# A change to a kernel

A Trainium2 kernel in raw Bass for eight cores. Each change is traced through the code before it is run; then its result is given, and at the end why.

## The inputs

From the reference program:

~~~python
kernel_name = 'mk_sandwich_d2_jaxref_1024_851b07'
~~~

The reference program's inputs, by name, type and shape, before any split over the cores:

~~~text
L0_attn_x: float32 [16, 2048, 1024]
L0_attn_wq_w: float32 [1024, 1024]
L0_attn_wq_b: float32 [1024]
L0_attn_wk_w: float32 [1024, 1024]
L0_attn_wk_b: float32 [1024]
L0_attn_wv_w: float32 [1024, 1024]
L0_attn_wv_b: float32 [1024]
L0_attn_wo_w: float32 [1024, 1024]
L0_attn_wo_b: float32 [1024]
L0_ffn_W_r: float32 [1024, 1024]
L0_ffn_W_k: float32 [1024, 1024]
L0_ffn_W_v: float32 [1024, 1024]
L0_ffn_mu_r: float32 [1024]
L0_ffn_mu_k: float32 [1024]
L1_attn_Wqkv: float32 [3072, 1024]
L1_attn_Wout: float32 [1024, 1024]
L1_ffn_w_gate: int32 [3072, 1024]
L1_ffn_w_up: int32 [3072, 1024]
L1_ffn_w_down: int32 [1024, 3072]
~~~

## The kernel

This version passes the check below. Parts that the changes do not touch are left out, as marked.

~~~python
import numpy as np
import ml_dtypes
from contextlib import ExitStack
import concourse.bass as bass
import concourse.mybir as mybir
from concourse.bass_utils import run_bass_kernel_spmd
F32 = mybir.dt.float32
BF16 = mybir.dt.bfloat16
I32 = mybir.dt.int32
ALU = mybir.AluOpType
AF = mybir.ActivationFunctionType
AX = mybir.AxisListType.X
NCORES = 8
D = 1024
SEQLEN = 2048
TOK = 4096
STRIPE = 512
NSTRIPE = TOK // STRIPE
TPS = 4
NCH = D // 128
H = 16
DH = 64
BS = 256
HID = 3072
EPS = 1e-5
class Sems:
    def __init__(self, nc, stack, tag):
        self.nc, self.stack, self.tag = nc, stack, tag
    def new(self, name):
        return self.stack.enter_context(self.nc.semaphore(f"{self.tag}_{name}"))
class Map:
    def __init__(self, nc, offset, end):
        self.nc, self.at, self.end = nc, offset, end
    def __call__(self, name, shape, dtype):
        size = shape[1] * (4 if dtype == F32 else 2)
        t = self.nc.alloc_sbuf_tensor_at(name, shape, dtype, offset=self.at)
        self.at += -(-size // 32) * 32
        assert self.at <= self.end, (name, self.at, self.end)
        return t[:]
class Stream:
    NXL, NXN, NXT = 2, 4, 2
    def __init__(self, nc, stack, sb):
        def new(name):
            return stack.enter_context(nc.semaphore(name))
        self.s_xl = [new(f"x_loaded{i}") for i in range(self.NXL)]
        self.s_xt = [new(f"x_again{i}") for i in range(self.NXT)]
        self.s_st = [new(f"stored{i}") for i in range(self.NXT)]
        self.s_mvi, self.s_lni = new("in_mean_var"), new("in_params")
        self.s_xn, self.s_T = new("xn"), new("dma_transposed")
        self.s_mvo, self.s_lno = new("out_mean_var"), new("out_params")
        self.s_ap = new("out_added")
        self.s_ident = new("ident_loaded")
        self.s_end = {e: new(f"end_{e}") for e in ("pe", "act", "dve", "pool", "sp")}
        self.ident = sb("c_ident", [128, 128], BF16)
        self.xl = [sb(f"c_xl{i}", [128, D], F32) for i in range(self.NXL)]
        self.xn = [sb(f"c_xn{i}", [128, D], BF16) for i in range(self.NXN)]
        self.xt = [sb(f"c_xt{i}", [128, D], F32) for i in range(self.NXT)]
        self.sti = sb("c_sti", [128, 48], F32)
        self.mvi = sb("c_mvi", [128, 8], F32)
        self.rsi = sb("c_rsi", [128, 4], F32)
        self.nbi = sb("c_nbi", [128, 4], F32)
        self.sto = sb("c_sto", [128, 48], F32)
        self.mvo = sb("c_mvo", [128, 8], F32)
        self.rso = sb("c_rso", [128, 4], F32)
        self.nbo = sb("c_nbo", [128, 4], F32)
        self.ve = sb("c_ve", [128, 1], F32)
        self.mhalf = sb("c_mhalf", [128, 1], F32)
    def wait_ended(self, e, me, k):
        for name in ("pe", "act", "dve", "pool", "sp"):
            if name != me:
                e.wait_ge(self.s_end[name], k)
    def leave(self, e, me):
        e.drain().then_inc(self.s_end[me], 1)
class Flow:
    def __init__(self, nc, stack, tag, st, cd, x_in, x_out, k, eps_out=EPS):
        self.tag, self.cd, self.k, self.st = tag, cd, k, st
        self.x_in, self.x_out, self.eps_out = x_in, x_out, eps_out
        self.N0 = 4 * NSTRIPE * k
        self.ident = st.ident
        self.sems = Sems(nc, stack, tag)
        self.s_T, self.s_lno, self.s_ap = st.s_T, st.s_lno, st.s_ap
        self.nbo, self.rso = st.nbo, st.rso
        self.next = None
    def in_pass(self, n):
        return n < 4 * NSTRIPE or self.next is not None
    def rows(self, n):
        if n >= 4 * NSTRIPE:
            n, x = n - 4 * NSTRIPE, self.x_out
        else:
            x = self.x_in
        return x[n * 128:(n + 1) * 128, :]
    def sp_x(self, e, n):
        st, g = self.st, self.N0 + n
        if g >= st.NXL:
            e.wait_ge(st.s_xn, g - st.NXL + 1)
        b = g - 4 * NSTRIPE
        if b >= 0:
            e.wait_ge(st.s_st[b % st.NXT], 16 * (b // st.NXT + 1))
        e.dma_start(st.xl[g % st.NXL], self.rows(n)).then_inc(
            st.s_xl[g % st.NXL], 16)
    def dve_stats_in(self, e, n):
        st, g = self.st, self.N0 + n
        q, x = g % 4, st.xl[g % st.NXL]
        e.wait_ge(st.s_xl[g % st.NXL], 16 * (g // st.NXL + 1))
        for hh in range(2):
            e.bn_stats(st.sti[:, q * 12 + hh * 6:q * 12 + hh * 6 + 6],
                       x[:, hh * 512:hh * 512 + 512])
        if g >= 4:
            e.wait_ge(st.s_lni, g - 3)
        e.drain()
        e.bn_aggr(st.mvi[:, 2 * q:2 * q + 2],
                  st.sti[:, q * 12:q * 12 + 12]).then_inc(st.s_mvi, 1)
    def pool_params(self, e, mv, rs, nb, q, eps):
        st = self.st
        e.tensor_scalar(st.ve, mv[:, 2 * q + 1:2 * q + 2], eps, None, ALU.add)
        e.drain()
        e.tensor_tensor(rs[:, q:q + 1], st.ve, st.mhalf, ALU.pow)
        e.drain()
        return e.tensor_scalar(nb[:, q:q + 1], mv[:, 2 * q:2 * q + 1],
                               rs[:, q:q + 1], -1.0, ALU.mult, ALU.mult)
    def pool_params_in(self, e, n):
        st, g = self.st, self.N0 + n
        e.wait_ge(st.s_mvi, g + 1)
        if g >= 4:
            e.wait_ge(st.s_xn, g - 3)
        self.pool_params(e, st.mvi, st.rsi, st.nbi, g % 4, EPS).then_inc(st.s_lni, 1)
    def act_xn(self, e, n):
        st, g = self.st, self.N0 + n
        q = g % 4
        e.wait_ge(st.s_lni, g + 1)
        if n >= 4:
            e.wait_ge(st.s_T, 16 * (self.tr_x(n - 4) + 1))
        e.activation(st.xn[g % st.NXN], st.xl[g % st.NXL], AF.Identity,
                     bias=st.nbi[:, q:q + 1],
                     scale=st.rsi[:, q:q + 1]).then_inc(st.s_xn, 1)
    def x_cols(self, n):
        if n >= 4 * NSTRIPE:
            return self.next.own_cols(n - 4 * NSTRIPE)
        return self.own_cols(n)
    def sp_tr(self, e, i, dst, src):
        if i >= 1:
            e.wait_ge(self.s_T, 16 * i)
        e.dma_start_transpose(dst, src).then_inc(self.s_T, 16)
    def sp_tr_x(self, e, n):
        st, g = self.st, self.N0 + n
        e.wait_ge(st.s_xn, g + 1)
        if n % 4 == 0:
            self.sp_wait_xnT(e, n // 4)
        self.sp_tr(e, self.tr_x(n), self.x_cols(n), st.xn[g % st.NXN])
    def sp_x_again(self, e, n):
        st, g = self.st, self.N0 + n
        r = g % st.NXT
        if g >= st.NXT:
            e.wait_ge(st.s_st[r], 16 * (g // st.NXT))
        e.dma_start(st.xt[r], self.rows(n)).then_inc(st.s_xt[r], 16)
    def dve_stats_out(self, e, n, half, src):
        q = n % 4
        e.bn_stats(self.st.sto[:, q * 12 + half * 6:q * 12 + half * 6 + 6], src)
    def dve_aggr_out(self, e, n):
        st, g = self.st, self.N0 + n
        q = g % 4
        if g >= 4:
            e.wait_ge(st.s_lno, g - 3)
        e.drain()
        e.bn_aggr(st.mvo[:, 2 * q:2 * q + 2],
                  st.sto[:, q * 12:q * 12 + 12]).then_inc(st.s_mvo, 1)
    def pool_params_out(self, e, n):
        st, g = self.st, self.N0 + n
        e.wait_ge(st.s_mvo, g + 1)
        self.pool_params(e, st.mvo, st.rso, st.nbo, g % 4,
                         self.eps_out).then_inc(st.s_lno, 1)
    def dve_add(self, e, n, halves):
        st, g = self.st, self.N0 + n
        q, xt = g % 4, st.xt[g % st.NXT]
        e.wait_ge(st.s_xt[g % st.NXT], 16 * (g // st.NXT + 1))
        e.wait_ge(st.s_lno, g + 1)
        e.tensor_scalar(xt, xt, st.nbo[:, q:q + 1], None, ALU.add)
        e.drain()
        for half in range(2):
            h = xt[:, half * 512:half * 512 + 512]
            e.scalar_tensor_tensor(h, halves[half], st.rso[:, q:q + 1], h,
                                   ALU.mult, ALU.add).then_inc(st.s_ap, 1)
    def act_norm(self, e, n):
        g, o = self.N0 + n, self.outb[n % 2]
        q = g % 4
        e.wait_ge(self.s_lno, g + 1)
        e.activation(o, o, AF.Identity, bias=self.nbo[:, q:q + 1],
                     scale=self.rso[:, q:q + 1]).then_inc(self.s_nrm, 1)
    def dve_final(self, e, n):
        st, g = self.st, self.N0 + n
        xt = st.xt[g % st.NXT]
        e.wait_ge(st.s_xt[g % st.NXT], 16 * (g // st.NXT + 1))
        e.wait_ge(self.s_nrm, n + 1)
        e.tensor_tensor(xt, xt, self.outb[n % 2], ALU.add).then_inc(st.s_ap, 2)
    def pool_store(self, e, n):
        st, g = self.st, self.N0 + n
        r = g % st.NXT
        e.wait_ge(st.s_ap, 2 * g + 2)
        e.dma_start(self.rows_out(n), st.xt[r]).then_inc(st.s_st[r], 16)
    def rows_out(self, n):
        return self.x_out[n * 128:(n + 1) * 128, :]
    @staticmethod
    def pool_load(e, sbuf, dram, cols, sem):
        e.dma_start(sbuf, dram.rearrange("(c p) h -> p c h", p=128)[:, :, cols]
                    ).then_inc(sem, 16)
class L0Attn(Flow):
    def __init__(self, nc, stack, sb, ps, st, cd, x_in, x_out, k):
        P = "p1"
        self.wq = sb(P + "_wq", [128, NCH * D], BF16)
        self.wk = sb(P + "_wk", [128, NCH * D], BF16)
        self.wv = sb(P + "_wv", [128, NCH * D], BF16)
        self.wo = sb(P + "_wo", [128, NCH * D], BF16)
        self.bq = sb(P + "_bq", [128, NCH], F32)
        self.bk = sb(P + "_bk", [128, NCH], F32)
        self.bvb = sb(P + "_bvb", [128, D], BF16)
        self.bob = sb(P + "_bob", [128, D], BF16)
        self.mask4 = sb(P + "_mask4", [128, 512], BF16)
        super().__init__(nc, stack, P, st, cd, x_in, x_out, k)
        self.xnT = sb(P + "_xnT", [128, NCH * 512], BF16)
        self.qf = sb(P + "_qf", [128, NCH * 512], BF16)
        self.kf = sb(P + "_kf", [128, TPS * D], BF16)
        self.vst = sb(P + "_vst", [128, TPS * D], BF16)
        self.ktm = sb(P + "_ktm", [128, TPS * D], BF16)
        self.sT = [sb(P + f"_sT{i}", [128, 2048], BF16) for i in range(2)]
        self.stb = [sb(P + f"_stb{i}", [128, 512], BF16) for i in range(2)]
        self.ofm = [sb(P + f"_ofm{i}", [128, D], BF16) for i in range(2)]
        self.outb = [sb(P + f"_out{i}", [128, D], F32) for i in range(2)]
        self.pj = [ps(P + f"_pj{i}", [128, 512], F32) for i in range(5)]
        self.po = [ps(P + f"_po{i}", [128, 512], F32) for i in range(2)]
        self.pst = ps(P + "_pst", [128, 512], F32)
        n = self.sems.new
        self.s_b, self.s_bb = n("bias"), [n("bias_v"), n("bias_o")]
        self.s_w = [n(f"w{i}") for i in range(8)]
        self.s_kmm, self.s_qmm, self.s_vmm = n("kmm"), n("qmm"), n("vmm")
        self.s_kf, self.s_qf, self.s_vf = n("kf"), n("qf"), n("vf")
        self.s_smm, self.s_msk = n("scores"), n("masked")
        self.s_omm, self.s_dmm = n("omm"), n("state_mm")
        self.s_scp, self.s_oev = n("state_bf16"), n("ofm")
        self.s_wmm, self.s_wf, self.s_nrm = n("wmm"), n("wf"), n("out_normed")
        self.ring = []
    def tr_k(self, s, t):
        return 4 + 8 * s + t
    def tr_x(self, n):
        return n if n < 4 else 8 * (n // 4) + n % 4
    def own_cols(self, n):
        t = n % 4
        return self.xnT.rearrange("p (c w) -> p c w", c=NCH)[
            :, :, t * 128:t * 128 + 128]
    def sp_wait_xnT(self, e, u):
        if u >= 1:
            e.wait_ge(self.s_vmm, 8 * u)
    def sp_tr_k(self, e, s, t):
        e.wait_ge(self.s_kf, 8 * s + 8)
        if s >= 1:
            e.wait_ge(self.s_dmm, 4 * s)
        self.sp_tr(e, self.tr_k(s, t),
                   self.ktm[:, t * D:(t + 1) * D].rearrange(
                       "p (c w) -> p c w", c=NCH),
                   self.kf[:, t * D:(t + 1) * D])
    def sp(self, e):
        cd = self.cd
        for t in range(2):
            self.sp_x(e, t)
        e.dma_start(self.bk, cd["l0a_bk"]).then_inc(self.s_b, 16)
        e.wait_ge(self.s_b, 16)
        e.dma_start(self.bq, cd["l0a_bq"]).then_inc(self.s_b, 16)
        e.wait_ge(self.s_b, 32)
        e.dma_start(self.mask4, cd["l0mask4"]).then_inc(self.s_b, 16)
        for t in range(TPS):
            self.sp_tr_x(e, t)
            if t < 2:
                self.sp_x(e, t + 2)
        for s in range(NSTRIPE):
            n = 4 * s
            self.sp_x(e, n + 4)
            self.sp_x(e, n + 5)
            if s >= 1:
                self.sp_x_again(e, n - 1)
            for t in range(TPS):
                self.sp_tr_k(e, s, t)
            self.sp_x(e, n + 6)
            self.sp_x(e, n + 7)
            for t in range(TPS):
                self.sp_tr_x(e, n + 4 + t)
                if t < 3:
                    self.sp_x_again(e, n + t)
        self.sp_x_again(e, 4 * NSTRIPE - 1)
    def pool_weight(self, e, i):
        w, d = ((self.wk, "l0a_wkT"), (self.wq, "l0a_wqT"),
                (self.wv, "l0a_wvT"), (self.wo, "l0a_woT"))[i // 2]
        cols = slice((i % 2) * 512, (i % 2) * 512 + 512)
        self.pool_load(e, w.rearrange("p (c h) -> p c h", c=NCH)[:, :, cols],
                       self.cd[d], cols, self.s_w[i])
    def pool(self, e):
        e.memset(self.st.mhalf, -0.5)
        self.pool_weight(e, 0)
        self.pool_weight(e, 1)
        for t in range(TPS):
            self.pool_params_in(e, t)
        for i in range(2, 6):
            self.pool_weight(e, i)
        e.dma_start(self.bvb, self.cd["l0a_bvb"]).then_inc(self.s_bb[0], 16)
        self.pool_weight(e, 6)
        self.pool_weight(e, 7)
        e.dma_start(self.bob, self.cd["l0a_bob"]).then_inc(self.s_bb[1], 16)
        for s in range(NSTRIPE):
            n = 4 * s
# ... lines 308 to 325 left out
    def take(self, e):
        g = len(self.ring)
        if g >= 5:
            sem, value = self.ring[g - 5]
            e.wait_ge(sem, value)
        return self.pj[g % 5]
    def pe_feat(self, e, s, co, w, sem, rel):
        bank = self.take(e)
        for c in range(NCH):
            ins = e.matmul(bank, w[:, c * D + co * 128:c * D + co * 128 + 128],
                           self.xnT[:, c * 512:(c + 1) * 512],
                           start=(c == 0), stop=(c == NCH - 1))
        ins.then_inc(sem, 1)
        self.ring.append((rel, 8 * s + co + 1))
    def pe_v(self, e, s, k):
        t, eh = k // 2, k % 2
        if s == 0 and k < 2:
            e.wait_ge(self.s_w[4 + eh], 16)
        bank = self.take(e)
        for c in range(NCH):
            ins = e.matmul(bank, self.xnT[:, c * 512 + t * 128:c * 512 + t * 128 + 128],
                           self.wv[:, c * D + eh * 512:c * D + eh * 512 + 512],
                           start=(c == 0), stop=(c == NCH - 1))
        ins.then_inc(self.s_vmm, 1)
        self.ring.append((self.s_vf, 8 * s + k + 1))
# ... lines 351 to 418 left out
    def pe_w(self, e, n):
        for eh in range(2):
            if n == 0:
                e.wait_ge(self.s_w[6 + eh], 16)
            bank = self.take(e)
            e.wait_ge(self.s_oev, 2 * n + 2)
            for c in range(NCH):
                ins = e.matmul(bank, self.ofm[n % 2][:, c * 128:(c + 1) * 128],
                               self.wo[:, c * D + eh * 512:c * D + eh * 512 + 512],
                               start=(c == 0), stop=(c == NCH - 1))
            ins.then_inc(self.s_wmm, 1)
            self.ring.append((self.s_wf, 2 * n + eh + 1))
# ... lines 431 to 462 left out
    def group_bank(self, s, kind, k):
        w, first = (2, 46 + 48 * (s - 1)) if s >= 1 else (0, 0)
        if kind == "k":
            g = first + k + (w if k >= 2 else 0)
        elif kind == "q":
            g = first + 8 + w + k
        elif kind == "v":
            g = first + w + (16, 16, 16, 16, 20, 20, 24, 24)[k] + k
        elif kind == "s":
            t, q = k // 4, k % 4
            g = first + w + (20, 26, 32, 38)[t] + q
        else:
            t, eh = k // 2, k % 2
            if t == 3:
                g = 46 + 48 * s + (2 if s + 1 < NSTRIPE else 0) + eh
            else:
                g = first + w + (36, 42, 44)[t] + eh
        return self.pj[g % 5]
    def act_k(self, e, s, co):
        e.wait_ge(self.s_kmm, 8 * s + co + 1)
        if s >= 1 and co == 0:
            e.wait_ge(self.s_T, 16 * (self.tr_k(s - 1, 3) + 1))
        if s == 0 and co == 0:
            e.wait_ge(self.s_b, 48)
        e.activation(
            self.kf.rearrange("p (t c w) -> p t c w", t=TPS, c=NCH)[:, :, co, :],
            self.group_bank(s, "k", co).rearrange("p (t w) -> p t w", t=TPS),
            AF.Identity, bias=self.bk[:, co:co + 1]).then_inc(self.s_kf, 1)
    def act_q(self, e, s, co):
        e.wait_ge(self.s_qmm, 8 * s + co + 1)
        e.activation(self.qf[:, co * 512:(co + 1) * 512],
                     self.group_bank(s, "q", co), AF.Identity,
                     bias=self.bq[:, co:co + 1]).then_inc(self.s_qf, 1)
    def act_state(self, e, n):
        e.wait_ge(self.s_dmm, n + 1)
        e.activation(self.stb[n % 2], self.pst, AF.Copy).then_inc(self.s_scp, 1)
    def act_o(self, e, n):
        for half in range(2):
            e.wait_ge(self.s_omm, 2 * n + half + 1)
            if n >= 2 and half == 0:
                e.wait_ge(self.s_wmm, 2 * n - 2)
            e.activation(self.ofm[n % 2][:, half * 512:half * 512 + 512],
                         self.po[half], AF.Copy).then_inc(self.s_oev, 1)
# ... lines 506 to 527 left out
    def dve_v(self, e, s, k):
        t, eh = k // 2, k % 2
        e.wait_ge(self.s_vmm, 8 * s + k + 1)
        if s == 0 and k == 0:
            e.wait_ge(self.s_bb[0], 16)
        e.tensor_tensor(self.vst[:, t * D + eh * 512:t * D + eh * 512 + 512],
                        self.group_bank(s, "v", k),
                        self.bvb[:, eh * 512:eh * 512 + 512],
                        ALU.add).then_inc(self.s_vf, 1)
    def dve_mask(self, e, n):
        for q in range(4):
            e.wait_ge(self.s_smm, 4 * n + q + 1)
            e.tensor_tensor(self.sT[n % 2][:, q * 512:(q + 1) * 512],
                            self.group_bank(n // 4, "s", 4 * (n % 4) + q),
                            self.mask4, ALU.mult).then_inc(self.s_msk, 1)
    def dve_w(self, e, n):
        o = self.outb[n % 2]
        if n == 0:
            e.wait_ge(self.s_bb[1], 16)
        e.drain()
        for eh in range(2):
            h = slice(eh * 512, eh * 512 + 512)
            e.wait_ge(self.s_wmm, 2 * n + eh + 1)
            e.tensor_tensor(o[:, h], self.group_bank(n // 4, "w", 2 * (n % 4) + eh),
                            self.bob[:, h], ALU.add).then_inc(self.s_wf, 1)
        e.drain()
        for eh in range(2):
            self.dve_stats_out(e, n, eh, o[:, eh * 512:eh * 512 + 512])
        self.dve_aggr_out(e, n)
    def pe_psum_read(self, e):
        e.wait_ge(self.s_wf, 8 * NSTRIPE)
        e.wait_ge(self.s_scp, 4 * NSTRIPE)
# ... lines 560 to 589 left out
class L0Ffn(Flow):
    W, OFF = 528, 16
    def __init__(self, nc, stack, sb, ps, st, cd, x_in, x_out, k):
        P = "p2"
# ... lines 594 to 597 left out
        self.muk = sb(P + "_muk", [128, NCH], F32)
        super().__init__(nc, stack, P, st, cd, x_in, x_out, k)
        self.xnT = [sb(P + f"_xnT{i}", [128, NCH * self.W], BF16) for i in range(2)]
        self.xr = sb(P + "_xr", [128, NCH * 512], BF16)
# ... lines 602 to 605 left out
        self.kact = sb(P + "_kact", [128, NCH * 512], BF16)
        self.outb = [sb(P + f"_out{i}", [128, D], F32) for i in range(2)]
        self.pj = [ps(P + f"_pj{i}", [128, 512], F32) for i in range(8)]
        n = self.sems.new
        self.s_mu = n("mu")
        self.s_w = [n(f"w{i}") for i in range(6)]
# ... lines 612 to 614 left out
        self.s_krel, self.s_ksq = n("krelu"), n("kact")
        self.s_rs, self.s_out, self.s_nrm = n("r"), n("out"), n("out_normed")
    def x3(self, u):
        return self.xnT[u % 2].rearrange("p (c w) -> p c w", c=NCH)
    @staticmethod
    def tr_x(n):
        return 64 + n
    def own_cols(self, n):
        o = self.OFF + (n % 4) * 128
        return self.x3(n // 4)[:, :, o:o + 128]
    def sp_wait_xnT(self, e, u):
        if u >= 2:
            e.wait_ge(self.s_xr, u - 1)
            e.wait_ge(self.s_carry, u)
    def sp(self, e):
        self.st.wait_ended(e, "sp", self.k)
        e.dma_start(self.mur, self.cd["l0f_mur"]).then_inc(self.s_mu, 16)
        e.wait_ge(self.s_mu, 16)
        e.dma_start(self.muk, self.cd["l0f_muk"]).then_inc(self.s_mu, 16)
        self.sp_x(e, 4)
        self.sp_x(e, 5)
        for s in range(NSTRIPE):
            n = 4 * s
            for t in range(TPS):
                self.sp_tr_x(e, n + 4 + t)
                if t < 2:
                    self.sp_x(e, n + 6 + t)
                elif s + 1 < NSTRIPE:
                    self.sp_x(e, n + 6 + t)
                if t >= 1:
                    self.sp_x_again(e, n + t - 1)
            self.sp_x_again(e, n + 3)
    def pool_weight(self, e, i):
        w, d = ((self.wk, "l0f_wkT"), (self.wr, "l0f_wrT"),
                (self.wv, "l0f_wvT"))[i // 2]
        cols = slice((i % 2) * 512, (i % 2) * 512 + 512)
        self.pool_load(e, w.rearrange("p (c h) -> p c h", c=NCH)[:, :, cols],
                       self.cd[d], cols, self.s_w[i])
    def pool_square(self, e, s, co):
        i = 8 * s + co
        e.wait_ge(self.s_krel, i + 1)
        if s >= 1 and co == 0:
            e.wait_ge(self.s_vmm, 8 * s)
        k = self.krelu[i % 2]
        e.tensor_tensor(self.kact[:, co * 512:(co + 1) * 512], k, k,
                        ALU.mult).then_inc(self.s_ksq, 1)
    def pool(self, e):
        self.st.wait_ended(e, "pool", self.k)
# ... lines 663 to 679 left out
    def g_k(s, co):
        return 24 * s + co
    @staticmethod
    def g_r(s, t, eh):
        return 24 * s + 8 + 4 * t + eh
    @staticmethod
    def g_v(s, t, eh):
        return 24 * s + 10 + 4 * t + eh
    def pe_bank(self, e, g):
        if g >= 8:
            s, k = (g - 8) // 24, (g - 8) % 24
            if k < 8:
                e.wait_ge(self.s_krel, 8 * s + k + 1)
            else:
                t, w = (k - 8) // 4, (k - 8) % 4
                e.wait_ge(self.s_rs if w < 2 else self.s_out,
                          8 * s + 2 * t + w % 2 + 1)
        return self.pj[g % 8]
    def pe_psum_read(self, e):
        e.wait_ge(self.s_out, 8 * NSTRIPE)
        e.wait_ge(self.s_rs, 8 * NSTRIPE)
# ... lines 701 to 737 left out
    def act_relu(self, e, s, co):
        i = 8 * s + co
        e.wait_ge(self.s_kmm, i + 1)
        if i >= 2:
            e.wait_ge(self.s_ksq, i - 1)
        e.activation(self.krelu[i % 2], self.pj[self.g_k(s, co) % 8],
                     AF.Relu).then_inc(self.s_krel, 1)
# ... lines 745 to 765 left out
    def dve_carry(self, e, u):
        o = self.OFF - 1
        if u % (NSTRIPE // 2) == 0:
            e.drain()
            if u == 0:
                self.st.wait_ended(e, "dve", self.k)
            e.memset(self.x3(u)[:, :, o:o + 1], 0.0).then_inc(self.s_carry, 1)
        else:
            e.drain()
            e.tensor_copy(self.x3(u)[:, :, o:o + 1],
                          self.x3(u - 1)[:, :, o + 512:o + 513]).then_inc(
                              self.s_carry, 1)
    def dve_mix_k(self, e, u, c0, c1):
# ... lines 779 to 783 left out
        d = self.dT.rearrange("p (c w) -> p c w", c=NCH)
        e.drain()
        e.tensor_tensor(d[:, c0:c1, :], x[:, c0:c1, self.OFF:self.OFF + 512],
                        x[:, c0:c1, self.OFF - 1:self.OFF + 511], ALU.subtract)
        e.drain()
        for c in range(c0, c1):
            ins = e.scalar_tensor_tensor(
                self.xk[:, c * 512:(c + 1) * 512], d[:, c, :],
                self.muk[:, c:c + 1], x[:, c, self.OFF - 1:self.OFF + 511],
                ALU.mult, ALU.add)
        if c1 == NCH:
            ins.then_inc(self.s_xk, 1)
    def dve_mix_r(self, e, u):
        x = self.x3(u)
        d = self.dT.rearrange("p (c w) -> p c w", c=NCH)
        if u >= 1:
            e.wait_ge(self.s_rmm, 8 * u)
        for c in range(NCH):
            ins = e.scalar_tensor_tensor(
                self.xr[:, c * 512:(c + 1) * 512], d[:, c, :],
                self.mur[:, c:c + 1], x[:, c, self.OFF - 1:self.OFF + 511],
                ALU.mult, ALU.add)
        ins.then_inc(self.s_xr, 1)
    def dve_out(self, e, n):
        s, t = n // 4, n % 4
        o = self.outb[n % 2]
        e.drain()
        for eh in range(2):
            h = slice(eh * 512, eh * 512 + 512)
            e.wait_ge(self.s_vmm, 2 * n + eh + 1)
            e.wait_ge(self.s_rs, 2 * n + eh + 1)
            e.tensor_tensor(o[:, h], self.pj[self.g_v(s, t, eh) % 8],
                            self.rsig[n % 2][:, h], ALU.mult).then_inc(self.s_out, 1)
            e.drain()
            self.dve_stats_out(e, n, eh, o[:, h])
        self.dve_aggr_out(e, n)
# ... lines 820 to 843 left out
class L1Attn(Flow):
    def __init__(self, nc, stack, sb, ps, st, cd, x_in, x_out, k):
        P = "p3"
# ... lines 847 to 851 left out
        self.cmask = sb(P + "_cmask", [128, 128], BF16)
        super().__init__(nc, stack, P, st, cd, x_in, x_out, k)
        self.xnT = [sb(P + f"_xnT{i}", [128, NCH * 512], BF16) for i in range(2)]
        self.raw = [sb(P + f"_raw{i}", [128, 2048], BF16) for i in range(2)]
# ... lines 856 to 862 left out
        self.ofm = [sb(P + f"_ofm{i}", [128, D], BF16) for i in range(2)]
        self.outb = [sb(P + f"_out{i}", [128, D], F32) for i in range(2)]
        self.nmx = sb(P + "_nmx", [128, 16], F32)
        self.rcp = sb(P + "_rcp", [128, 8], F32)
# ... lines 867 to 881 left out
    def dense_start(s):
        return 0 if s < 0 else 24 if s == 0 else 52 + 32 * (s - 1)
    def g_q(self, u, co):
        return self.dense_start(u - 1) + co
    def g_k(self, u, co):
        return self.dense_start(u - 1) + 8 + (4 if u >= 2 else 0) + co
    def g_v(self, u, t, eh):
        k = 2 * t + eh
        if u == 0:
            return 16 + k
        return self.dense_start(u - 1) + 16 + (4 if u >= 2 else 0) + k + (
            4 if k >= 4 else 0)
    def g_w(self, s, t, eh):
        last = NSTRIPE - 1
        if t >= 2:
            k = 2 * (t - 2) + eh
            if s == last:
                return self.dense_start(last) + 8 + k
            return self.dense_start(s + 1) + (0 if s + 1 == last else 8) + k
        k = 2 * t + eh
        if s == last:
            return self.dense_start(last) + 4 + k
        return self.dense_start(s) + 20 + (4 if s >= 1 else 0) + k
    @staticmethod
    def tr_start(s):
        return 104 if s == 0 else 110 + 8 * (s - 1) - (4 if s == NSTRIPE else 0)
    def tr_x(self, n):
        u, t = n // 4, n % 4
        if u < 2:
            return 96 + n
        return self.tr_start(u - 2) + (2 if u >= 3 else 0) + t
    def tr_o(self, s, t):
        if t >= 2:
            return self.tr_start(s + 1) + t - 2
        return self.tr_start(s) + (2 if s >= 1 else 0) + (
            4 if s <= NSTRIPE - 2 else 0) + t
    def own_cols(self, n):
        t = n % 4
        return self.xnT[(n // 4) % 2].rearrange("p (c w) -> p c w", c=NCH)[
            :, :, t * 128:t * 128 + 128]
    def sp_wait_xnT(self, e, u):
        if u >= 2:
            e.wait_ge(self.s_mm, self.g_v(u - 2, 3, 1) + 1)
    def sp_tr_o(self, e, s, t):
        b = t // 2
        e.wait_ge(self.s_on, 16 * s + 8 * b + 8)
        if t >= 2:
            e.wait_ge(self.s_mm, self.g_w(s, t - 2, 1) + 1)
        elif s >= 1:
            e.wait_ge(self.s_mm, self.g_w(s - 1, t + 2, 1) + 1)
        self.sp_tr(e, self.tr_o(s, t),
                   self.ofm[t % 2].rearrange("p (c w) -> p c w", c=NCH),
                   self.otm[b][:, (t % 2) * D:(t % 2) * D + D])
    def sp_swap(self, e, u, r):
        i = 4 * u + r
        e.wait_ge(self.s_ev, (self.g_q(u, 4 * r + 3) if r < 2 else
                              self.g_k(u, 4 * r - 5)) + 1)
        if i >= 2:
            e.wait_ge(self.s_rot, i - 1)
        for q in range(4):
            e.dma_start(self.swp[i % 2][32 * q:32 * q + 32, :],
                        self.raw[i % 2][32 * (q ^ 1):32 * (q ^ 1) + 32, :]
                        ).then_inc(self.s_sw[i % 2], 16)
    def sp(self, e):
        self.st.wait_ended(e, "sp", self.k)
        e.dma_start(self.cmask, self.cd["l1cmask"]).then_inc(self.s_tab[2], 16)
        self.sp_x(e, 4)
        self.sp_x(e, 5)
        for n in range(4, 8):
            self.sp_tr_x(e, n)
            if n < 6:
                self.sp_x(e, n + 2)
            if n == 5:
                self.sp_swap(e, 0, 0)
        for r in range(1, 4):
            self.sp_swap(e, 0, r)
        for s in range(NSTRIPE):
            more, nxt = s + 2 <= NSTRIPE, s + 1 < NSTRIPE
            n = 4 * s + 8
            if more:
                self.sp_x(e, n)
                self.sp_x(e, n + 1)
            if s >= 1:
                self.sp_tr_o(e, s - 1, 2)
                self.sp_tr_o(e, s - 1, 3)
                self.sp_x_again(e, 4 * s - 2)
                self.sp_x_again(e, 4 * s - 1)
            if nxt:
                self.sp_swap(e, s + 1, 0)
            if more:
                self.sp_tr_x(e, n)
                self.sp_x(e, n + 2)
                self.sp_tr_x(e, n + 1)
                self.sp_x(e, n + 3)
                self.sp_tr_x(e, n + 2)
            if nxt:
                self.sp_swap(e, s + 1, 1)
            if more:
                self.sp_tr_x(e, n + 3)
            if nxt:
                self.sp_swap(e, s + 1, 2)
            self.sp_tr_o(e, s, 0)
            self.sp_tr_o(e, s, 1)
            self.sp_x_again(e, 4 * s)
            self.sp_x_again(e, 4 * s + 1)
            if nxt:
                self.sp_swap(e, s + 1, 3)
        last = NSTRIPE - 1
        self.sp_tr_o(e, last, 2)
        self.sp_tr_o(e, last, 3)
        self.sp_x_again(e, 4 * last + 2)
        self.sp_x_again(e, 4 * last + 3)
    def pool_weight(self, e, i):
        w, d, j = ((self.wqkv, "l1a_wqkvT", i) if i < 6 else
                   (self.wout, "l1a_woutT", i - 6))
        cols = slice(j * 512, j * 512 + 512)
        self.pool_load(e, w.rearrange("p (c h) -> p c h", c=NCH)[:, :, cols],
                       self.cd[d], cols, self.s_w[i])
    def pool_tables(self, e):
        e.dma_start(self.cosT, self.cd["l1cos"]).then_inc(self.s_tab[0], 16)
        e.dma_start(self.ssT, self.cd["l1sin"]).then_inc(self.s_tab[1], 16)
    def pool_out(self, e, n):
        self.pool_params_out(e, n)
        self.pool_store(e, n)
# ... lines 1006 to 1027 left out
    def pe_bank(self, e, g):
        if g >= 4:
            e.wait_ge(self.s_ev, g - 3)
        return self.pj[g % 4]
    def pe_qk(self, e, u, co, woff, g):
        if u == 0 and co % 4 == 0:
            e.wait_ge(self.s_w[(woff + co * 128) // 512], 16)
        bank = self.pe_bank(e, g)
        for c in range(NCH):
            o = c * self.W3 + woff + co * 128
            ins = e.matmul(bank, self.wqkv[:, o:o + 128],
                           self.xnT[u % 2][:, c * 512:(c + 1) * 512],
                           start=(c == 0), stop=(c == NCH - 1))
        ins.then_inc(self.s_mm, 1)
    def pe_v(self, e, u, t, eh):
        if u == 0 and t == 0:
            e.wait_ge(self.s_w[4 + eh], 16)
        bank = self.pe_bank(e, self.g_v(u, t, eh))
        for c in range(NCH):
            o = c * self.W3 + 2 * D + eh * 512
            ins = e.matmul(bank,
                           self.xnT[u % 2][:, c * 512 + t * 128:c * 512 + t * 128 + 128],
                           self.wqkv[:, o:o + 512],
                           start=(c == 0), stop=(c == NCH - 1))
        ins.then_inc(self.s_mm, 1)
    def pe_w(self, e, s, t, eh):
        if s == 0 and t == 0:
            e.wait_ge(self.s_w[6 + eh], 16)
        if eh == 0:
            e.wait_ge(self.s_T, 16 * (self.tr_o(s, t) + 1))
        bank = self.pe_bank(e, self.g_w(s, t, eh))
        for c in range(NCH):
            ins = e.matmul(bank, self.ofm[t % 2][:, c * 128:(c + 1) * 128],
                           self.wout[:, c * D + eh * 512:c * D + eh * 512 + 512],
                           start=(c == 0), stop=(c == NCH - 1))
        ins.then_inc(self.s_mm, 1)
# ... lines 1064 to 1091 left out
    def pe_probT(self, e, i):
        e.wait_ge(self.s_exp, i + 1)
        if i >= 1:
            e.wait_ge(self.s_pte, i)
        for k in range(6):
            ins = e.transpose(self.ppt[:, k * 128:(k + 1) * 128],
                              self.prob[i % 2][:, k * 128:(k + 1) * 128],
                              self.ident)
        ins.then_inc(self.s_pt, 1)
# ... lines 1101 to 1123 left out
    def pe_psum_read(self, e):
        e.wait_ge(self.s_ev, self.g_w(NSTRIPE - 1, 3, 1) + 1)
        e.wait_ge(self.s_on, 16 * NSTRIPE)
# ... lines 1127 to 1129 left out
        for co in range(NCH):
            self.pe_qk(e, 0, co, 0, self.g_q(0, co))
        for co in range(NCH):
# ... lines 1133 to 1172 left out
    def act_raw(self, e, u, r, co, g):
        i = 4 * u + r
        e.wait_ge(self.s_mm, g + 1)
        if i >= 2 and co % 4 == 0:
            e.wait_ge(self.s_rot, i - 1)
        e.activation(self.raw[i % 2][:, (co % 4) * 512:(co % 4) * 512 + 512],
                     self.pj[g % 4], AF.Copy,
                     scale=DH ** -0.5 if r < 2 else 1.0).then_inc(self.s_ev, 1)
    def act_v(self, e, u, t, eh):
        g = self.g_v(u, t, eh)
        e.wait_ge(self.s_mm, g + 1)
        if u >= 2 and eh == 0:
            e.wait_ge(self.s_omm, 16 * (u - 1))
        e.activation(
            self.v1[u % 2].rearrange("p (t h c) -> p t h c", t=TPS, h=H)
            [:, t, 8 * eh:8 * eh + 8, 0:64],
            self.pj[g % 4].rearrange("p (h c) -> p h c", c=64),
            AF.Copy).then_inc(self.s_ev, 1)
    def act_w(self, e, s, t, eh):
        g, n = self.g_w(s, t, eh), 4 * s + t
        e.wait_ge(self.s_mm, g + 1)
        if n >= 2 and eh == 0:
            e.wait_ge(self.s_ap, 2 * (self.N0 + n) - 2)
        e.activation(self.outb[n % 2][:, eh * 512:eh * 512 + 512],
                     self.pj[g % 4], AF.Copy).then_inc(self.s_ev, 1)
    def act_probT(self, e, i):
        e.wait_ge(self.s_pt, i + 1)
        if i >= 2:
            e.wait_ge(self.s_omm, i - 1)
        e.activation(self.probT[i % 2], self.ppt, AF.Copy).then_inc(self.s_pte, 1)
    def act_exp(self, e, i):
        e.wait_ge(self.s_max, i + 1)
        if i >= 2:
            e.wait_ge(self.s_pt, i - 1)
        m = (i % 4) * 4
        for hi in range(2):
            for qt, (c0, c1) in enumerate(((0, 128), (128, 384))):
                ins = e.activation(
                    self.prob[i % 2][:, hi * 384 + c0:hi * 384 + c1],
                    self.psc[:, hi * 512 + c0:hi * 512 + c1], AF.Exp,
                    bias=self.nmx[:, m + 2 * qt + hi:m + 2 * qt + hi + 1])
        ins.then_inc(self.s_exp, 1)
    def act(self, e):
        self.st.wait_ended(e, "act", self.k)
        for co in range(NCH):
# ... lines 1218 to 1220 left out
        for co in range(NCH):
# ... lines 1222 to 1256 left out
    def dve_rope(self, e, u, r):
# ... lines 1258 to 1265 left out
        if i == 0:
            e.wait_ge(self.s_tab[0], 16)
            e.wait_ge(self.s_tab[1], 16)
        e.wait_ge(self.s_ev, (self.g_q(u, 4 * r + 3) if r < 2 else
                              self.g_k(u, 4 * r - 5)) + 1)
        if u >= 2:
# ... lines 1272 to 1275 left out
        e.drain()
        e.tensor_tensor(dst, dst, swp, ALU.add).then_inc(self.s_rot, 1)
    def dve_max(self, e, i):
        e.wait_ge(self.s_smm, i + 1)
        if i >= 4:
            e.wait_ge(self.s_exp, i - 3)
        m = (i % 4) * 4
        sc = self.psc.rearrange("p (h c) -> p h c", h=2)
        e.tensor_reduce(self.nmx[:, m:m + 2], sc[:, :, 0:128], AX, ALU.max,
                        negate=True)
        e.tensor_reduce(self.nmx[:, m + 2:m + 4], sc[:, :, 128:384], AX,
                        ALU.max, negate=True).then_inc(self.s_max, 1)
    def dve_norm(self, e, i):
# ... lines 1289 to 1298 left out
        e.tensor_tensor(
            self.otm[b].rearrange("p (q h c) -> p q h c", q=2, h=H)
            [:, :, 2 * p:2 * p + 2, :], o[:, :, :, 0:64],
            rc.unsqueeze(3).to_broadcast([128, 2, 2, 64]),
            ALU.mult).then_inc(self.s_on, 1)
    def dve_stats(self, e, n):
        s, t = n // 4, n % 4
        for eh in range(2):
            e.wait_ge(self.s_ev, self.g_w(s, t, eh) + 1)
            self.dve_stats_out(e, n, eh, self.outb[n % 2][:, eh * 512:eh * 512 + 512])
        self.dve_aggr_out(e, n)
    def dve_out(self, e, n):
        self.dve_add(e, n, [self.outb[n % 2][:, h * 512:h * 512 + 512]
                            for h in range(2)])
# ... lines 1313 to 1352 left out
class L1Ffn(Flow):
    def __init__(self, nc, stack, sb, ps, st, cd, x_in, x_out, k):
        P = "p4"
# ... lines 1356 to 1376 left out
    def tr_x(n):
        return 152 + n if n < 4 else 160 + n
    def own_cols(self, n):
        t = n % TPS
        return self.xnT.rearrange("p (c w) -> p c w", c=NCH)[
            :, :, t * 128:t * 128 + 128]
    def sp_wait_xnT(self, e, u):
        e.wait_ge(self.s_umm, 24 * u)
    def sp(self, e):
        for s in range(NSTRIPE):
            if s + 1 < NSTRIPE:
                for t in range(TPS):
                    self.sp_x(e, 4 * s + 4 + t)
            self.sp_x_again(e, 4 * s)
            self.sp_x_again(e, 4 * s + 1)
            if s + 1 < NSTRIPE:
                for t in range(TPS):
                    self.sp_tr_x(e, 4 * s + 4 + t)
            self.sp_x_again(e, 4 * s + 2)
            self.sp_x_again(e, 4 * s + 3)
    def pool_w_in(self, e, b):
        for w, d, sem in ((self.wg[b], "l1f_wgT", self.s_wg[b]),
                          (self.wu[b], "l1f_wuT", self.s_wu[b])):
            self.pool_load(e, w.rearrange("p (c h) -> p c h", c=NCH),
                           self.cd[d], slice(b * 768, b * 768 + 768), sem)
    def pool_w_out(self, e, b):
        self.pool_load(e, self.wd[b].rearrange("p (c d) -> p c d", c=6),
                       self.cd["l1f_wdT"][b * 768:b * 768 + 768, :],
                       slice(0, D), self.s_wd[b])
# ... lines 1406 to 1420 left out
    def act(self, e):
        self.st.wait_ended(e, "act", self.k)
        for s in range(NSTRIPE):
            for hc in range(self.NHC):
                i = 24 * s + hc
                e.wait_ge(self.s_gmm, i + 1)
                if i >= 2:
                    e.wait_ge(self.s_ha, i - 1)
                e.activation(self.silu[hc % 2], self.pg[(2 * hc) % 4], AF.Silu,
                             scale=1.0 / 127.0).then_inc(self.s_sil, 1)
                if s + 1 < NSTRIPE and hc in (7, 11, 15, 19):
                    self.act_xn(e, 4 * s + 4 + (hc - 7) // 4)
    def dve(self, e):
        self.st.wait_ended(e, "dve", self.k)
        for s in range(NSTRIPE):
            for hc in range(self.NHC):
# ... lines 1437 to 1441 left out
                e.tensor_tensor(self.hact[hc],
                                self.pg[(2 * hc + 1) % 4],
                                self.silu[hc % 2], ALU.mult).then_inc(self.s_ha, 1)
                if s + 1 < NSTRIPE and hc in (4, 8, 12, 16):
                    self.dve_stats_in(e, 4 * s + 4 + (hc - 4) // 4)
# ... lines 1447 to 1454 left out
    def pe(self, e):
        self.prev.pe_psum_read(e)
        for s in range(NSTRIPE):
# ... lines 1458 to 1474 left out
            for t in range(TPS):
                for eh in range(2):
                    g = 8 * s + 2 * t + eh
                    if g >= 3:
                        e.wait_ge(self.s_ap, 2 * self.N0 + g - 2)
                    for hc in range(self.NHC):
                        if t == 0 and eh == 0:
# ... lines 1482 to 1497 left out
    def __init__(self, nc, offset, end, own):
        self.row = Map(nc, offset, end)
        self.own = own
    def __call__(self, name, shape, dtype):
        for prefix, at in self.own:
            if name.startswith(prefix):
                return at(name, shape, dtype)
        return self.row(name, shape, dtype)
def _host_prep(inputs):
# ... lines 1507 to 1509 left out
    def T(a):
        return np.ascontiguousarray(np.asarray(a).T)
# ... lines 1512 to 1519 left out
    shared["l0a_bvb"] = np.ascontiguousarray(np.tile(
        np.asarray(inputs["L0_attn_wv_b"]).astype(f32, copy=False)[None, :],
        (128, 1)))
    shared["l0a_bob"] = np.ascontiguousarray(np.tile(
# ... lines 1524 to 1551 left out
    shared["l0mask4"] = np.ascontiguousarray(
        np.tile((ck <= cq).astype(bf16), (1, 4)))
# ... lines 1554 to 1556 left out
    shared["l1cos"] = np.ascontiguousarray(np.tile(np.cos(ang), (4, 1))
# ... lines 1558 to 1564 left out
W_SHAPES = {
# ... lines 1566 to 1579 left out
def build_program():
    nc = bass.Bass("TRN2", target_bir_lowering=False)
    stack = ExitStack()
    cd = {}
    for name in sorted(W_SHAPES):
        shp, dt = W_SHAPES[name]
        cd[name] = nc.dram_tensor(name, shp, dt, kind="ExternalInput").ap()
    st = Stream(nc, stack, Map(nc, SB0, ARENA))
    x_first = nc.dram_tensor("x_in", [TOK, D], F32, kind="ExternalInput").ap()
    y_last = nc.dram_tensor("y", [TOK, D], F32, kind="ExternalOutput").ap()
    xs = [x_first] + [nc.dram_tensor(f"xmid{k}", [TOK, D], F32,
# ... lines 1591 to 1615 left out
    for k, cls in enumerate((L0Attn, L0Ffn, L1Attn, L1Ffn)):
        with ExitStack() as own:
            def ps(n, shape, dt, own=own):
                return own.enter_context(nc.psum_tensor(n, shape, dt))[:]
# ... lines 1620 to 1622 left out
    with nc.Block() as blk:
        @blk.tensor
        def _(e):
            e.wait_ge(st.s_ident, 16)
            for p in passes:
                p.pe(e)
                st.leave(e, "pe")
        @blk.scalar
        def _(e):
            for p in passes:
                p.act(e)
                st.leave(e, "act")
        @blk.vector
        def _(e):
            for p in passes:
                p.dve(e)
                st.leave(e, "dve")
        @blk.gpsimd
        def _(e):
            for p in passes:
                p.pool(e)
                st.leave(e, "pool")
        @blk.sync
        def _(e):
            e.dma_start(st.ident, cd["ident"]).then_inc(st.s_ident, 16)
            for p in passes:
                p.sp(e)
                st.leave(e, "sp")
# ... lines 1651 to 1666 left out
~~~

## The check

Each version is built for the chip and then run in the instruction-level simulator with its race detector on. The run must end, and the outputs must be finite and agree with the reference within bounds. A version can fail by a data race, a semaphore race, a deadlock, NaN or inf, wrong values, a read of memory that it has not written, or a refusal by the build. The simulator fills memory that was never written with NaN and refuses most reads of bytes that still belong to an earlier tile.

## Change 1, to the kernel above

~~~diff
--- before.py
+++ after.py
@@ -49,6 +49,7 @@
         self.s_xn, self.s_T = new("xn"), new("dma_transposed")
         self.s_mvo, self.s_lno = new("out_mean_var"), new("out_params")
         self.s_ap = new("out_added")
+        self.s_pp, self.pp = new("params_step"), 0
         self.s_ident = new("ident_loaded")
         self.s_end = {e: new(f"end_{e}") for e in ("pe", "act", "dve", "pool", "sp")}
         self.ident = sb("c_ident", [128, 128], BF16)
@@ -65,6 +66,8 @@
         self.nbo = sb("c_nbo", [128, 4], F32)
         self.ve = sb("c_ve", [128, 1], F32)
         self.mhalf = sb("c_mhalf", [128, 1], F32)
+    def xbuf(self, g):
+        return self.xt[g - 2] if g in (2, 3) else self.xl[g % self.NXL]
     def wait_ended(self, e, me, k):
         for name in ("pe", "act", "dve", "pool", "sp"):
             if name != me:
@@ -91,16 +94,15 @@
         return x[n * 128:(n + 1) * 128, :]
     def sp_x(self, e, n):
         st, g = self.st, self.N0 + n
-        if g >= st.NXL:
+        if g >= 4:
             e.wait_ge(st.s_xn, g - st.NXL + 1)
         b = g - 4 * NSTRIPE
         if b >= 0:
             e.wait_ge(st.s_st[b % st.NXT], 16 * (b // st.NXT + 1))
-        e.dma_start(st.xl[g % st.NXL], self.rows(n)).then_inc(
-            st.s_xl[g % st.NXL], 16)
+        e.dma_start(st.xbuf(g), self.rows(n)).then_inc(st.s_xl[g % st.NXL], 16)
     def dve_stats_in(self, e, n):
         st, g = self.st, self.N0 + n
-        q, x = g % 4, st.xl[g % st.NXL]
+        q, x = g % 4, st.xbuf(g)
         e.wait_ge(st.s_xl[g % st.NXL], 16 * (g // st.NXL + 1))
         for hh in range(2):
             e.bn_stats(st.sti[:, q * 12 + hh * 6:q * 12 + hh * 6 + 6],
@@ -112,10 +114,13 @@
                   st.sti[:, q * 12:q * 12 + 12]).then_inc(st.s_mvi, 1)
     def pool_params(self, e, mv, rs, nb, q, eps):
         st = self.st
-        e.tensor_scalar(st.ve, mv[:, 2 * q + 1:2 * q + 2], eps, None, ALU.add)
-        e.drain()
-        e.tensor_tensor(rs[:, q:q + 1], st.ve, st.mhalf, ALU.pow)
-        e.drain()
+        e.tensor_scalar(st.ve, mv[:, 2 * q + 1:2 * q + 2], eps, None,
+                        ALU.add).then_inc(st.s_pp, 1)
+        e.wait_ge(st.s_pp, st.pp + 1)
+        e.tensor_tensor(rs[:, q:q + 1], st.ve, st.mhalf, ALU.pow).then_inc(
+            st.s_pp, 1)
+        e.wait_ge(st.s_pp, st.pp + 2)
+        st.pp += 2
         return e.tensor_scalar(nb[:, q:q + 1], mv[:, 2 * q:2 * q + 1],
                                rs[:, q:q + 1], -1.0, ALU.mult, ALU.mult)
     def pool_params_in(self, e, n):
@@ -130,7 +135,7 @@
         e.wait_ge(st.s_lni, g + 1)
         if n >= 4:
             e.wait_ge(st.s_T, 16 * (self.tr_x(n - 4) + 1))
-        e.activation(st.xn[g % st.NXN], st.xl[g % st.NXL], AF.Identity,
+        e.activation(st.xn[g % st.NXN], st.xbuf(g), AF.Identity,
                      bias=st.nbi[:, q:q + 1],
                      scale=st.rsi[:, q:q + 1]).then_inc(st.s_xn, 1)
     def x_cols(self, n):
@@ -152,6 +157,8 @@
         r = g % st.NXT
         if g >= st.NXT:
             e.wait_ge(st.s_st[r], 16 * (g // st.NXT))
+        else:
+            e.wait_ge(st.s_xn, g + 3)
         e.dma_start(st.xt[r], self.rows(n)).then_inc(st.s_xt[r], 16)
     def dve_stats_out(self, e, n, half, src):
         q = n % 4
@@ -197,6 +204,18 @@
         r = g % st.NXT
         e.wait_ge(st.s_ap, 2 * g + 2)
         e.dma_start(self.rows_out(n), st.xt[r]).then_inc(st.s_st[r], 16)
+    def dve_norm_out(self, e, n):
+        g, o = self.N0 + n, self.outb[n % 2]
+        q = g % 4
+        e.wait_ge(self.s_lno, g + 1)
+        e.tensor_scalar(o, o, self.rso[:, q:q + 1], self.nbo[:, q:q + 1],
+                        ALU.mult, ALU.add).then_inc(self.s_nrm, 1)
+    def pool_final(self, e, n):
+        st, g = self.st, self.N0 + n
+        xt = st.xt[g % st.NXT]
+        e.wait_ge(st.s_xt[g % st.NXT], 16 * (g // st.NXT + 1))
+        e.wait_ge(self.s_nrm, n + 1)
+        e.tensor_tensor(xt, xt, self.outb[n % 2], ALU.add).then_inc(st.s_ap, 2)
     def rows_out(self, n):
         return self.x_out[n * 128:(n + 1) * 128, :]
     @staticmethod
@@ -229,7 +248,8 @@
         self.po = [ps(P + f"_po{i}", [128, 512], F32) for i in range(2)]
         self.pst = ps(P + "_pst", [128, 512], F32)
         n = self.sems.new
-        self.s_b, self.s_bb = n("bias"), [n("bias_v"), n("bias_o")]
+        self.s_b = [n("bias_k"), n("bias_q"), n("mask")]
+        self.s_bb = [n("bias_v"), n("bias_o")]
         self.s_w = [n(f"w{i}") for i in range(8)]
         self.s_kmm, self.s_qmm, self.s_vmm = n("kmm"), n("qmm"), n("vmm")
         self.s_kf, self.s_qf, self.s_vf = n("kf"), n("qf"), n("vf")
@@ -259,17 +279,13 @@
                    self.kf[:, t * D:(t + 1) * D])
     def sp(self, e):
         cd = self.cd
-        for t in range(2):
+        for t in range(TPS):
             self.sp_x(e, t)
-        e.dma_start(self.bk, cd["l0a_bk"]).then_inc(self.s_b, 16)
-        e.wait_ge(self.s_b, 16)
-        e.dma_start(self.bq, cd["l0a_bq"]).then_inc(self.s_b, 16)
-        e.wait_ge(self.s_b, 32)
-        e.dma_start(self.mask4, cd["l0mask4"]).then_inc(self.s_b, 16)
+        e.dma_start(self.bk, cd["l0a_bk"]).then_inc(self.s_b[0], 16)
+        e.dma_start(self.bq, cd["l0a_bq"]).then_inc(self.s_b[1], 16)
+        e.dma_start(self.mask4, cd["l0mask4"]).then_inc(self.s_b[2], 16)
         for t in range(TPS):
             self.sp_tr_x(e, t)
-            if t < 2:
-                self.sp_x(e, t + 2)
         for s in range(NSTRIPE):
             n = 4 * s
             self.sp_x(e, n + 4)
@@ -280,10 +296,11 @@
                 self.sp_tr_k(e, s, t)
             self.sp_x(e, n + 6)
             self.sp_x(e, n + 7)
+            self.sp_x_again(e, n)
+            self.sp_x_again(e, n + 1)
             for t in range(TPS):
                 self.sp_tr_x(e, n + 4 + t)
-                if t < 3:
-                    self.sp_x_again(e, n + t)
+            self.sp_x_again(e, n + 2)
         self.sp_x_again(e, 4 * NSTRIPE - 1)
     def pool_weight(self, e, i):
         w, d = ((self.wk, "l0a_wkT"), (self.wq, "l0a_wqT"),
@@ -483,13 +500,15 @@
         if s >= 1 and co == 0:
             e.wait_ge(self.s_T, 16 * (self.tr_k(s - 1, 3) + 1))
         if s == 0 and co == 0:
-            e.wait_ge(self.s_b, 48)
+            e.wait_ge(self.s_b[0], 16)
         e.activation(
             self.kf.rearrange("p (t c w) -> p t c w", t=TPS, c=NCH)[:, :, co, :],
             self.group_bank(s, "k", co).rearrange("p (t w) -> p t w", t=TPS),
             AF.Identity, bias=self.bk[:, co:co + 1]).then_inc(self.s_kf, 1)
     def act_q(self, e, s, co):
         e.wait_ge(self.s_qmm, 8 * s + co + 1)
+        if s == 0 and co == 0:
+            e.wait_ge(self.s_b[1], 16)
         e.activation(self.qf[:, co * 512:(co + 1) * 512],
                      self.group_bank(s, "q", co), AF.Identity,
                      bias=self.bq[:, co:co + 1]).then_inc(self.s_qf, 1)
@@ -537,6 +556,8 @@
     def dve_mask(self, e, n):
         for q in range(4):
             e.wait_ge(self.s_smm, 4 * n + q + 1)
+            if n == 0 and q == 0:
+                e.wait_ge(self.s_b[2], 16)
             e.tensor_tensor(self.sT[n % 2][:, q * 512:(q + 1) * 512],
                             self.group_bank(n // 4, "s", 4 * (n % 4) + q),
                             self.mask4, ALU.mult).then_inc(self.s_msk, 1)
~~~

### Trace

1. The hunks in order.
 - Stream `__init__`: new semaphore `s_pp` ("params_step") and Python counter `pp`.
 - `xbuf(g)`: g = 2, 3 map to `xt[0]`, `xt[1]`; every other g maps to `xl[g % 2]`.
 - `sp_x`: the `s_xn` wait now starts at g = 4 instead of g = 2; the destination is `xbuf(g)`; the semaphore stays `s_xl[g % 2]`.
 - `dve_stats_in`, `act_xn`: read `xbuf(g)`.
 - `pool_params`: two drains become waits on `s_pp`.
 - `sp_x_again`: for g < 2, a wait on `s_xn >= g + 3`.
 - `dve_norm_out`, `pool_final`: new methods.
 - L0Attn: `s_b` becomes three semaphores for `bk`, `bq`, `mask4`.
 - L0Attn `sp`: four `sp_x` at once, no waits between the bias loads, and `sp_x_again` calls moved.
 - `act_k`, `act_q`, `dve_mask`: first-trip waits on `s_b[0]`, `s_b[1]`, `s_b[2]`.

2. The first four loads, L0Attn, N0 = 0. SP issues `for t in range(TPS): self.sp_x(e, t)`. With `if g >= 4`, no trip waits; b = g - 32 is negative, so the `s_st` wait is skipped too.
 - g = 0: `xl[0]`, `s_xl[0]` += 16.
 - g = 1: `xl[1]`, `s_xl[1]` += 16.
 - g = 2: `xt[0]`, `s_xl[0]` += 16.
 - g = 3: `xt[1]`, `s_xl[1]` += 16.
 The four destinations are distinct, so no bytes collide. Two DMAs are in flight on each semaphore.

3. Can the wait for g = 0 be met by the load of g = 2? The waiter is `e.wait_ge(st.s_xl[g % st.NXL], 16 * (g // st.NXL + 1))`: g = 0 waits for 16, g = 2 for 32, both on `s_xl[0]`. The increments are 16 from load 0 and 16 from load 2. Before the change, load 2 waited for `s_xn >= 1`, which `act_xn(0)` raises only after stats 0 had seen `s_xl[0] >= 16`; load 0's increments were therefore all in. That chain is gone.
 The Trainium skill's DMA page says that each participating engine posts its own +1, that the engines finish independently, and that two in-flight DMAs sharing a semaphore let a wait pass before the earlier one has fully landed. For example, 12 increments of load 0 and 4 of load 2 make 16 while part of `xl[0]` is still unwritten. Both being issued from SP gives no order: completion is not FIFO per issuing engine.
 Nothing else protects stats 0: `bn_stats` reads `xl[0]` straight after this wait. The same holds for g = 1 and g = 3 on `s_xl[1]`. This is a wait that different increments can meet.

4. Does any other wait put load 2 behind load 0? Between `sp_x(0)` and `sp_x(2)` SP runs only `sp_x(1)`, which waits on nothing. The ident load ahead of the pass is also issued without a wait. No line orders them, so the finding stands.

5. Later loads. g = 4 waits `s_xn >= 3`, so `act_xn(2)` is done, and with it stats 2, which had seen 32. Load 4 then raises `s_xl[0]` to 48, and its waiter asks for 16 * 3 = 48. g = 5 waits `s_xn >= 4`. A middle trip, g = 20, waits for 19, which retires g = 18. Only the first pair on each semaphore is exposed.

6. Reuse of `xt[0]` and `xt[1]`. `sp_x_again(0)` waits `s_xn >= 3`, the end of `act_xn(2)`; `act_xn(2)` follows Pool's parameters, which follow stats 2. `sp_x_again(1)` waits `s_xn >= 4`. Both readers are past before the overwrite. `act_xn(2)` needs nothing from `sp_x_again`, so these waits make no cycle.

7. `pool_params`. First call: pp = 0, `tensor_scalar` raises to 1, wait 1, `pow` raises to 2, wait 2, pp = 2. Second call: 3 and 4. Only Pool increments it, one at a time, and each wait is met by the instruction just issued. The counter lives on Stream and so continues across passes.
 Is `st.mhalf` complete before `pow`? The lost drain used to cover `e.memset(self.st.mhalf, -0.5)`. Now the memset carries no increment, and `pow` follows a later `tensor_scalar` whose completion was awaited. Each Q7 core handles its own 16 partitions of both instructions and finishes its share of one before starting the next, so the memset's bytes precede that completion by the skill's account of the cores. Whether the detector infers as much is not stated. This comes later than step 3 in any case, because Pool first waits `s_mvi >= 1`.

8. Biases. Each of `s_b[0..2]` takes one DMA of 16, and each waiter asks for 16. `act_k` at s = 0, co = 0 covers `bk`, `act_q` covers `bq`, and `dve_mask` at n = 0, q = 0 covers `mask4`. These are clean, and the split respects the very rule that step 3 breaks.

9. SP reordering, stripe s = 1, n = 4. `sp_x_again(4)` waits for `s_st[0] >= 32`, the store of tile 2; `sp_x_again(5)` waits for `s_st[1] >= 32`, the store of tile 3. Tile 3's reload is issued at the top of this stripe. Its output matmuls sit at group 46 + 2 + eh, right after two K groups of stripe 1, whose `xnT` was transposed in stripe 0. No need for stripe 2's transposes appears there. `sp_x_again(n + 2)` now follows `sp_tr_x(n + 7)`, which needs `act_xn(n + 7)`; whether DVE or Pool puts tile n + 2's output ahead of the stats or parameters of n + 7 is in lines left out (`dve`, `pool`, `act`), so this stays open.
 At s = 7, `sp_x_again(31)` still closes the pass; n + 4 + t then names the next pass's first tiles, g = 32..35, which `xbuf` maps to `xl`.

10. `dve_norm_out` and `pool_final` have no caller in the diff, so they emit nothing. `s_pp`, plus two extra semaphores for `s_b`, makes three more; the total cannot be formed from the printed lines.

11. Ranking. Step 3 is met by the first wait of `dve_stats_in` and is present on every schedule, since loads 0 and 2 are never ordered. The SP order of step 9 and the memset of step 7 are only possible faults and come later. A stale read of `xl[0]` is the consequence, but the root is the shared counter, so the forecast is a semaphore race on `s_xl[0]`, repeated on `s_xl[1]`.

Verdict before the run: it fails with a semaphore race (chance of passing: 5 in 100).

### Result

The version failed with a semaphore race.

~~~text
SemaphoreRace: DVE (I-21254) waits for semaphore $100 x_loaded0 >= 16, which can be met by SP (I-28426) (incremented it to 16) and also by SP (I-28428) (incremented it to 32): on hardware the wait may pass after either.
~~~

## Trying a fix

Step 3 found it. DVE's `x_loaded0 >= 16` is the wait of `dve_stats_in` for g = 0; SP's I-28426 and I-28428, reaching 16 and 32, are loads 0 and 2. `x_loaded1` has the same slip. Loads 2 and 3 need their own semaphores.

~~~diff
--- before.py
+++ after.py
@@ -51,4 +51,5 @@
         self.s_ap = new("out_added")
         self.s_pp, self.pp = new("params_step"), 0
+        self.s_xf = [new(f"x_first{i}") for i in range(2)]
         self.s_ident = new("ident_loaded")
         self.s_end = {e: new(f"end_{e}") for e in ("pe", "act", "dve", "pool", "sp")}
@@ -69,4 +70,8 @@
     def xbuf(self, g):
         return self.xt[g - 2] if g in (2, 3) else self.xl[g % self.NXL]
+    def xsem(self, g):
+        if g in (2, 3):
+            return self.s_xf[g - 2], 16
+        return self.s_xl[g % self.NXL], 16 * (g // self.NXL + (1 if g < 2 else 0))
     def wait_ended(self, e, me, k):
         for name in ("pe", "act", "dve", "pool", "sp"):
@@ -100,9 +105,9 @@
         if b >= 0:
             e.wait_ge(st.s_st[b % st.NXT], 16 * (b // st.NXT + 1))
-        e.dma_start(st.xbuf(g), self.rows(n)).then_inc(st.s_xl[g % st.NXL], 16)
+        e.dma_start(st.xbuf(g), self.rows(n)).then_inc(st.xsem(g)[0], 16)
     def dve_stats_in(self, e, n):
         st, g = self.st, self.N0 + n
         q, x = g % 4, st.xbuf(g)
-        e.wait_ge(st.s_xl[g % st.NXL], 16 * (g // st.NXL + 1))
+        e.wait_ge(*st.xsem(g))
         for hh in range(2):
             e.bn_stats(st.sti[:, q * 12 + hh * 6:q * 12 + hh * 6 + 6],
~~~

Loads 0 to 3 now each raise a separate semaphore. Load 4 is the second on `s_xl[0]`, waits for `s_xn >= 3`, and its reader asks for 32, so later counts fit. Two more semaphores are spent, and a left-out wait on `s_xl` would now be 16 too high, which is unlikely. The memset of `mhalf` without an awaited increment, and the moved `sp_x_again` calls, could still show a hidden fault. Chance of passing: 77 in 100.

The patched version passed the check.

The pass confirms that counting loads 2 and 3 on `s_xf` clears the race; the patched version was not run on a chip. It cures the fault: four loads still start at once, and no order is added. It gives up no overlap and costs two semaphores. No left-out wait on `s_xl` blocked the run, the possibility that the forecast guessed at. The printed code shows no other place with this slip.

## Why change 1 failed

The rule is that a wait for a count must not be met by an increment that is ordered neither after the wait nor after the increments it counts. The Trainium skill's DMA page gives the reason: engines finish independently, so a later DMA can fill an earlier one's count. Before the change, `if g >= st.NXL` held load 2 behind `act_xn(0)`. On a chip, `bn_stats` could read `xl[0]` before it has landed (not run).

The trace in hindsight. The forecast before the change was run was right, and step 3 decided it. Step 5's counts (48 for g = 4, 19 for g = 20) hold in the failing version; in the patched version the wait for g = 4 becomes 32, and the 19 stays. Step 9 left the DVE, Pool and ACT order open because those lines are left out. The patched version keeps the moved `sp_x_again` calls and passed, so no deadlock comes from them in the simulator. The memset before `pow` that step 7 doubted is also in the patched version, where the check accepted it; that answers step 7's question about the detector and settles nothing about the chip.

To carry over. When a change lets more DMAs be in flight at once, check the semaphores as well as the buffers: separate destinations do not help if two unordered loads still count on one semaphore and a wait on it asks for the count of only one of them.
